# A change to a kernel

A Trainium2 kernel in Tile for eight cores. Each change is traced through the code before it is run; then its result is given, and at the end why.

## The inputs

From the reference program:

~~~python
kernel_name = 'mk_recurrent_d1_jaxref_r8_216fce'
_drawn_inputs = setup_float32
def setup_float32(seed: int=0):
    np.random.seed(seed)
    _w = jnp.asarray
    def _L0_attn_setup():
        import jax, jax.numpy as jnp
        import numpy as np
        B, T, C, H = (2, 256, 256, 16)
        HD = C // H
        BASE = 10000.0
        def _rope_tables(seq_len, d):
            p = jnp.arange(d // 2, dtype=jnp.float32)
            theta = jnp.power(BASE, -2.0 ** p / d)
            pos = jnp.arange(1, seq_len + 1, dtype=jnp.float32)[:, None]
            c = pos * theta
            ang = jnp.concatenate([c, c], axis=-1)
            return (jnp.cos(ang), jnp.sin(ang))
        def _rope(x):
            d = x.shape[-1]
            cos, sin = _rope_tables(x.shape[-2], d)
            half = d // 2
            x_rot = jnp.concatenate([-x[..., half:], x[..., :half]], axis=-1)
            return x * cos + x_rot * sin
        key = jax.random.key(0)
        k1, k2, k3 = jax.random.split(key, 3)
        x = jax.random.normal(k1, (B, T, C), dtype=jnp.float32)
        Wqkv = jax.random.normal(k2, (3 * C, C), dtype=jnp.float32) * 0.02
        bqkv = jnp.zeros((3 * C,), dtype=jnp.float32)
        Wo = jax.random.normal(k3, (C, C), dtype=jnp.float32) * 0.02
        bo = jnp.zeros((C,), dtype=jnp.float32)
        return {'x': x, 'Wqkv': Wqkv, 'bqkv': bqkv, 'Wo': Wo, 'bo': bo}
    _L0_attn_in = _L0_attn_setup()
    def _L0_ffn_setup():
        import math
        import jax, jax.numpy as jnp
        import numpy as np
        DIM = 256
        RANK = 8
        B, T = (4, 512)
        def _orthogonal(key, n):
            a = jax.random.normal(key, (n, n), dtype=jnp.float32)
            q, r = jnp.linalg.qr(a)
            q = q * jnp.sign(jnp.diagonal(r))[None, :]
            return q
        key = jax.random.key(0)
        kx, kf = jax.random.split(key)
        x = jax.random.normal(kx, (B, T, DIM), dtype=jnp.float32)
        fkeys = jax.random.split(kf, RANK)
        factors = jnp.stack([_orthogonal(fkeys[r], DIM) * (r + 1) ** (-0.5) for r in range(RANK)])
        bias = jnp.zeros((DIM,), dtype=jnp.float32)
        return {'x': x, 'factors': factors, 'bias': bias}
    _L0_ffn_in = _L0_ffn_setup()
    _d = {'L0_attn_x': _L0_attn_in['x'], 'L0_attn_Wqkv': _L0_attn_in['Wqkv'], 'L0_attn_bqkv': _L0_attn_in['bqkv'], 'L0_attn_Wo': _L0_attn_in['Wo'], 'L0_attn_bo': _L0_attn_in['bo'], 'L0_ffn_factors': _L0_ffn_in['factors'], 'L0_ffn_bias': _L0_ffn_in['bias']}
    _x0 = _d['L0_attn_x']
    _d['L0_attn_x'] = jax.random.normal(jax.random.fold_in(jax.random.key(0), 1), (4, 512, 256), dtype=_x0.dtype)
    del _x0
    return _d
def setup_float32(seed=0):
    import zlib
    import numpy as np
    out = dict(_drawn_inputs(seed))
    spreads = {'L0_attn_bqkv': (0.0, 0.754), 'L0_attn_bo': (0.0, 0.397), 'L0_ffn_bias': (0.0, 0.8)}
    factors = {'L0_attn_Wqkv': 8.0, 'L0_attn_Wo': 4.974}
    for name, (base, spread) in spreads.items():
        noise = np.random.default_rng([zlib.crc32(name.encode()), seed]).standard_normal(out[name].shape)
        drawn = base * np.exp(spread * noise) if base else spread * noise
        out[name] = jnp.asarray(drawn.astype(out[name].dtype))
    for name, factor in factors.items():
        out[name] = (out[name] * factor).astype(out[name].dtype)
    return out
def setup_inputs():
    return {k: jnp.asarray(v).astype(jnp.bfloat16) for k, v in setup_float32(0).items()}
~~~

## The kernel

This version passes the check below.

~~~python
import contextlib
import numpy as np
import ml_dtypes
import concourse.bass as bass
from concourse import mybir
from concourse.libnrt import PhysicalAddress, get_dma_mask_from_physical, logical_to_physical_core_id
F32 = mybir.dt.float32
BF = mybir.dt.bfloat16
F16 = mybir.dt.float16
AF = mybir.ActivationFunctionType
OP = mybir.AluOpType
AX = mybir.AxisListType
PSUM = bass.MemoryType.PSUM
POOL = mybir.EngineType.Pool
MROW = 22
def input_shard_spec():
    return {"L0_attn_x": (("core_a", "core_b"), None, None)}
def _consts():
    ident = np.eye(128)
    sel = np.zeros((128, 256))
    for h in range(8):
        base = (h // 4) * 128 + (h % 4) * 32
        for e in range(16):
            sel[h * 16 + e, base + e] = 1.0
        for d in range(8):
            sel[h * 16 + d + 8, base + 16 + d] = -1.0
            sel[h * 16 + d, base + 16 + d + 8] = 1.0
    for j in range(8):
        sel[:, 32 * j + MROW] = 0.0
    dup = np.zeros((128, 128))
    for a in range(128):
        for b in range(128):
            if a // 32 == b // 32 and a % 16 == b % 16 and a % 32 != MROW and b % 32 != MROW:
                dup[a, b] = 0.25
    neg = np.zeros((128, 4))
    neg[MROW::32, 2:] = -1.0
    p = np.arange(8, dtype=np.float32)
    theta = np.power(np.float32(10000.0), (-(np.float32(2.0) ** p) / np.float32(16))).astype(np.float32)
    pos = np.arange(1, 513, dtype=np.float32)[:, None]
    c = (pos * theta).astype(np.float32)
    ang = np.concatenate([c, c], axis=-1).astype(np.float64)
    tab = np.zeros((128, 512))
    for j in range(4):
        tab[32 * j:32 * j + 16] = np.cos(ang).T
        tab[32 * j + 16:32 * j + 32] = np.sin(ang).T
        tab[32 * j + MROW] = 1.0
    mains, masks, tabs = [], [], []
    def bands(row):
        mask = np.where(row[None, :] > row[:, None], -1.0e30, 0.0)
        m2 = np.tile(mask.reshape(4, 32, 128).transpose(1, 0, 2).reshape(32, 512), (4, 1))
        m1 = np.tile(mask.T.reshape(4, 32, 128).transpose(1, 0, 2).reshape(32, 512), (4, 1))
        return np.concatenate([m1, m2], axis=1)
    for par in range(2):
        row = np.concatenate([np.arange(par, 128, 2), np.arange(1 - par, 128, 2)])
        perm = np.zeros((128, 128))
        perm[row, np.arange(128)] = 1.0
        mains.append(np.concatenate([sel, perm, neg, ident, dup], axis=1))
        masks.append(bands(row))
        tb = tab.reshape(128, 4, 128).copy()
        tb[:, 1::2] = tb[:, 1::2][:, :, row]
        tabs.append(tb.reshape(128, 512))
    masks.append(bands(np.arange(128)))
    return np.stack(mains).astype(ml_dtypes.bfloat16), np.stack(masks).astype(ml_dtypes.bfloat16), np.stack(tabs).astype(np.float16)
def _peer(arm, r):
    base = arm.logical - arm.logical % 8
    phys = logical_to_physical_core_id(base + r, arm.node_id_4)
    here = int(arm) % 128
    return (PhysicalAddress.from_phys(phys, node_id=arm.node_id_4), get_dma_mask_from_physical(here, phys),
            bin(get_dma_mask_from_physical(phys, here)).count("1"))
def kernel(tc, ins, outs):
    nc = tc.nc
    x = ins["L0_attn_x"]
    wqkv, bqkv = ins["L0_attn_Wqkv"], ins["L0_attn_bqkv"]
    wo, bo = ins["L0_attn_Wo"], ins["L0_attn_bo"]
    fac, fb = ins["L0_ffn_factors"], ins["L0_ffn_bias"]
    out = outs[0]
    main_np, mask_np, tab_np = _consts()
    mask_d = nc.inline_tensor(mask_np, name="c_mask")
    main_d = nc.inline_tensor(main_np, name="c_main")
    tab_d = nc.inline_tensor(tab_np, name="c_tab")
    hp_g = nc.gpsimd.partition_id() % 2
    hp_s = nc.sync.partition_id() % 2
    hp_a = nc.scalar.partition_id() % 2
    with tc.tile_pool(name="sb", bufs=1) as sb, \
            tc.tile_pool(name="p1", bufs=2, space=PSUM) as pp1, \
            tc.tile_pool(name="p2", bufs=3, space=PSUM) as pp2, \
            tc.tile_pool(name="pym", bufs=1, space=PSUM) as pym:
        xr = sb.tile([128, 4, 256], BF, name="xr")
        cm = sb.tile([128, 644], BF, name="cm")
        mks = [sb.tile([128, 2, 4, 128], BF, name=f"mk{k}") for k in range(2)]
        wr = sb.tile([128, 3, 256], BF, name="wr")
        bcol = sb.tile([128, 4], BF, name="bcol")
        tab = sb.tile([128, 512], F16, name="tab")
        fr = sb.tile([128, 2, 8, 256], BF, name="fr")
        wor = sb.tile([128, 2, 2, 128], BF, name="wor")
        fbr = sb.tile([128, 256], BF, name="fbr")
        bor = sb.tile([128, 256], BF, name="bor")
        xq = sb.tile([128, 256], BF, name="xq")
        sel = cm[:, 0:256]
        perm = cm[:, 256:384]
        neg = cm[:, 384:388]
        ident = cm[:, 388:516]
        dup = cm[:, 516:644]
        ones = sb.tile([128, 128], BF, name="ones")
        half = sb.tile([128, 128], BF, name="half")
        mxp = [sb.tile([128, 2, 128], BF, name=f"mxp{t}") for t in range(4)]
        vt = sb.tile([128, 4, 8, 17], BF, name="vt")
        eps = sb.tile([128, 1], F32, name="eps")
        quarter = sb.tile([128, 128], BF, name="quarter")
        gat = {k: sb.tile([128, 8, 256], BF, name=f"gat{k}") for k in (1, 2, 0)}
        osum = {k: sb.tile([128, 4, 256], BF, name=f"osum{k}") for k in (2, 0)}
        yr = sb.tile([128, 2, 64], BF, name="yr")
        yt = sb.tile([128, 2, 2, 64], BF, name="yt")
        yf = {k: sb.tile([128, 128], BF, name=f"yf{k}") for k in (2, 0)}
        def wrow(s, cc):
            return wr[:, s, cc * 128:(cc + 1) * 128]
        wqk = sb.tile([128, 2, 2, 256], BF, name="wqk")
        wv = sb.tile([128, 2, 128], BF, name="wv")
        wot = sb.tile([128, 2, 256], BF, name="wot")
        bpos = sb.tile([128, 4], F32, name="bpos")
        xn = sb.tile([128, 4, 256], BF, name="xn")
        st = sb.tile([128, 4, 6], F32, name="st")
        mv = sb.tile([128, 4, 2], F32, name="mv")
        rs = sb.tile([128, 4], F32, name="rs")
        xnt = sb.tile([128, 2, 512], BF, name="xnt")
        xno = sb.tile([128, 2, 3, 128], BF, name="xno")
        qs = sb.tile([128, 2, 512], BF, name="qs")
        ks = sb.tile([128, 2, 512], BF, name="ks")
        qd = sb.tile([128, 2, 512], BF, name="qd")
        fsum = sb.tile([128, 2, 256], BF, name="fsum")
        th = sb.tile([128, 3, 256], F32, name="th")
        g2t = sb.tile([128, 3, 256], F32, name="g2t")
        xg = sb.tile([128, 256], F32, name="xg")
        zer = sb.tile([128, 512], BF, name="zer")
        ym = pym.tile([128, 512], F32, name="ym")
        qp2 = ym[:, 136:392]
        def fill(n_):
            for _ in range(n_):
                nc.tensor.matmul(ym[:], zer[:, 0:128], zer[:], start=True, stop=True)
        def fillq():
            nc.tensor.matmul(ym[:, 136:376], zer[:, 0:128], zer[:, 0:240], start=True, stop=True, skip_group_check=True)
        def fillw(ap, n_):
            for _ in range(n_):
                nc.tensor.matmul(ap, zer[:, 0:128], zer[:], start=True, stop=True, skip_group_check=True)
        def stat(t):
            nc.vector.bn_stats(st[:, t], xr[:, t])
        def aggr(t):
            nc.vector.bn_aggr(mv[:, t], st[:, t])
        def rstd(hf):
            hs = slice(2 * hf, 2 * hf + 2)
            nc.scalar.activation(rs[:, hs], mv[:, hs, 1], AF.Sqrt, bias=eps[:])
            nc.vector.reciprocal(rs[:, hs], rs[:, hs])
        def norm(t):
            nc.vector.tensor_scalar(xn[:, t], xr[:, t], mv[:, t, 0:1], rs[:, t:t + 1], OP.subtract, OP.mult)
        def xtr(hf):
            xp = pp2.tile([128, 2, 256], F32, tag="s2", name="xp")
            for t in range(2):
                for cc in range(2):
                    nc.tensor.matmul(xp[:, cc, t * 128:(t + 1) * 128], xn[:, 2 * hf + t, cc * 128:(cc + 1) * 128], perm if t else ident, start=True, stop=True)
            c = slice(256 * hf, 256 * hf + 256)
            nc.scalar.copy(xnt[:, :, c], xp[:])
        def wtr(s):
            pw = pp2.tile([128, 2, 256], F32, tag="s2", name="pw")
            for cc in range(2):
                nc.tensor.matmul(pw[:, cc], wrow(s, cc), sel, start=True, stop=True)
            nc.scalar.copy(wqk[:, s], pw[:])
        def proj(s, hf):
            c = slice(256 * hf, 256 * hf + 256)
            if hf == 0:
                pj = pp1.tile([128, 2, 512], F32, tag="s1", name="pj")
            else:
                pj = pp2.tile([128, 2, 256], F32, tag="s2", name="pj")
            pjs = [pj[:, g, 0:256] for g in range(2)]
            for g in range(2):
                for cc in range(2):
                    nc.tensor.matmul(pjs[g], wqk[:, s, cc, g * 128:(g + 1) * 128], xnt[:, cc, c],
                                     start=(cc == 0), stop=(cc == 1))
            return pjs
        def rope(s, hf, pjs):
            c = slice(256 * hf, 256 * hf + 256)
            dst = (qs, ks)[s]
            for g in range(2):
                nc.vector.scalar_tensor_tensor(dst[:, g, c], pjs[g], bpos[:, 2 * s + g:2 * s + g + 1], tab[:, c], OP.add, OP.mult)
        def rope1(s, pjs):
            dst = (qs, ks)[s]
            for g in range(2):
                qf = sb.tile([128, 256], F32, name=f"qf{s}{g}")
                nc.scalar.activation(qf[:], pjs[g], AF.Identity, bias=bpos[:, 2 * s + g:2 * s + g + 1])
                nc.gpsimd.tensor_tensor(dst[:, g, 256:512], qf[:], tab[:, 256:512], OP.mult)
        def double(hf, g):
            c = slice(256 * hf, 256 * hf + 256)
            qdp = pp2.tile([128, 256], F32, tag="s2", name="qdp")
            nc.tensor.matmul(qdp[:], dup, qs[:, g, c], start=True, stop=True)
            nc.scalar.copy(qd[:, g, c], qdp[:])
        def vproj(hf):
            vps = pp2.tile([128, 2, 128], F32, tag="s2", name="vps")
            for kl in range(2):
                kb = 2 * hf + kl
                for cc in range(2):
                    nc.tensor.matmul(vps[:, kl], xnt[:, cc, kb * 128:(kb + 1) * 128], wv[:, cc], start=(cc == 0), stop=(cc == 1))
            nc.scalar.copy(vt[:, 2 * hf:2 * hf + 2, :, 0:16], vps[:].rearrange("p k (h d) -> p k h d", h=8))
        def fadd():
            fa = sb.tile([128, 2, 4, 256], F32, name="fa")
            fb2 = sb.tile([128, 2, 2, 256], F32, name="fb2")
            nc.gpsimd.tensor_tensor(fa[:], fr[:, :, 0:4], fr[:, :, 4:8], OP.add)
            nc.gpsimd.tensor_tensor(fb2[:], fa[:, :, 0:2], fa[:, :, 2:4], OP.add)
            nc.gpsimd.tensor_tensor(fsum[:], fb2[:, :, 0], fb2[:, :, 1], OP.add)
        def gate0():
            sc = float(1.0 / np.sqrt(8.0))
            for cc in range(2):
                xv_ = xnt[:, cc].rearrange("p (h c q) -> p h c q", h=2, c=2)
                nc.gpsimd.tensor_scalar(xno[:, cc, 0].rearrange("p (h q) -> p h q", h=2), xv_[:, :, 1, 0:64], sc, None, OP.mult)
                nc.gpsimd.tensor_scalar(xno[:, cc, 1:3], xv_[:, :, 0], sc, None, OP.mult)
        def gate1(b0, nb):
            hps = pp2.tile([128, nb, 256], F32, tag="s2", name="hps")
            for k in range(nb):
                for cc in range(2):
                    nc.tensor.matmul(hps[:, k], xno[:, cc, b0 + k], fsum[:, cc], start=(cc == 0), stop=False)
                nc.tensor.matmul(hps[:, k], ones[:], fbr[:], start=False, stop=True)
            nc.scalar.activation(th[:, b0:b0 + nb], hps[:], AF.Tanh, scale=0.5)
            nc.vector.scalar_tensor_tensor(g2t[:, b0:b0 + nb], th[:, b0:b0 + nb], 1.0, hps[:], OP.add, OP.mult)
        def wotr():
            wps = pp2.tile([128, 2, 256], BF, tag="s2", name="wps")
            for cc in range(2):
                for rb in range(2):
                    nc.tensor.transpose(wps[:, cc, rb * 128:(rb + 1) * 128], wor[:, rb, cc], ident)
            nc.scalar.mul(wot[:], wps[:], 0.5)
        def gate2():
            cps = pp2.tile([128, 256], F32, tag="s2", name="cps")
            for cc in range(2):
                nc.tensor.matmul(cps[:], bcol[:, 2 + cc:3 + cc].to_broadcast([128, 128]), wot[:, cc], start=(cc == 0), stop=False)
            nc.tensor.matmul(cps[:], half[:], bor[:], start=False, stop=True)
            nc.vector.tensor_tensor(xg[:], g2t[:, 0], cps[:], OP.mult)
            nc.gpsimd.tensor_tensor(xg[:], xg[:], xq[:], OP.add)
        units = [(1, (0, 1)), (3, (0,)), (3, (1,)), (2, (0,)), (2, (1,)), (0, (0, 1))]
        n = len(units)
        pairs = [(i, p) for i in range(n) for p in range(2)]
        s1t, s2t, qd2, pts, ybs = {}, {}, {}, {}, {}
        ybase = {1: 0, 3: 376, 2: 0, 0: 376}
        def yvw(t):
            return ym[:, ybase[t]:ybase[t] + 136].rearrange("p (h d) -> p h d", h=8)
        def S1(m):
            i, p = pairs[m]
            t, gs = units[i]
            nk = 128 * (t + 1)
            ps = s1t[m] = pp1.tile([128, 2, 512], F32, tag="s1", name="s1")
            for gi, g in enumerate(gs):
                for j in (2 * p, 2 * p + 1):
                    r = slice(32 * j, 32 * j + 32)
                    nc.tensor.matmul(ps[:, j % 2, gi * nk:gi * nk + nk], qd[r, g, 128 * t:128 * t + 128], ks[r, g, 0:nk],
                                     start=(gi == 0), stop=True, skip_group_check=True)
        def band(dst, mk_, j, which, r):
            pr = slice(32 * j, 32 * j + 32)
            nc.tensor.matmul(dst[:, 32 * r:32 * r + 32], mk_[pr, which, r], ident[pr, 32 * j:32 * j + 32],
                             start=False, stop=True, skip_group_check=True)
        def M1(m):
            i, p = pairs[m]
            t, gs = units[i]
            for gi in range(len(gs)):
                c0 = 128 * (t + 1) * gi + 128 * t
                for r in range(4):
                    for jl in range(2):
                        band(s1t[m][:, jl, c0:c0 + 128], mks[1 - t % 2], 2 * p + jl, 0, r)
        def red(m):
            i, p = pairs[m]
            t, gs = units[i]
            nk, ng = 128 * (t + 1), len(gs)
            mo = mxp[t][:, gs[0]:gs[0] + ng].rearrange("p g (j e) -> p j g e", e=32)[:, 2 * p:2 * p + 2, :, MROW]
            nc.vector.tensor_reduce(mo, s1t[m][:, :, 0:ng * nk].rearrange("p j (g k) -> p j g k", g=ng), AX.X, OP.max)
        def qmax(i):
            t, gs = units[i]
            ng = len(gs)
            for gi, g in enumerate(gs):
                o_ = qp2[:, gi * 128:gi * 128 + 128]
                nc.tensor.matmul(o_, dup, qs[:, g, 128 * t:128 * t + 128], start=True, stop=False)
                nc.tensor.matmul(o_, mxp[t][:, g], ident, start=False, stop=True)
            qd2[i] = sb.tile([128, ng, 128], BF, name=f"qd2{i}")
            qo, qi = qd2[i][:].rearrange("p g q -> p (g q)"), qp2[:, 0:128 * ng]
            if i == 0:
                nc.vector.tensor_copy(qo, qi)
            else:
                nc.scalar.copy(qo, qi)
            pts[i] = sb.tile([128, 4, ng, 128 * (t + 1)], BF, name=f"pt{i}")
        def S2(m):
            i, p = pairs[m ^ 1]
            t, gs = units[i]
            nk = 128 * (t + 1)
            js = (2 * p, 2 * p + 1)
            for j in js:
                s2t[i, j] = pp2.tile([128, 512], F32, tag="s2", name="s2")
            for gi, g in enumerate(gs):
                for kb in range(t + 1):
                    for j in js:
                        r = slice(32 * j, 32 * j + 32)
                        c0 = gi * nk + 128 * kb
                        nc.tensor.matmul(s2t[i, j][:, c0:c0 + 128], ks[r, g, kb * 128:(kb + 1) * 128], qd2[i][r, gi, :],
                                         start=(gi == 0 and kb == 0), stop=True, skip_group_check=True)
        def M2(m):
            i, p = pairs[m ^ 1]
            t, gs = units[i]
            nk = 128 * (t + 1)
            for gi in range(len(gs)):
                c0 = gi * nk + 128 * t
                for r in range(4):
                    for j in (2 * p, 2 * p + 1):
                        band(s2t[i, j][:, c0:c0 + 128], mks[1 - t % 2], j, 1, r)
        def ex(m, jl):
            i, p = pairs[m ^ 1]
            t, gs = units[i]
            j = 2 * p + jl
            w = 128 * (t + 1) * len(gs)
            nc.scalar.activation(pts[i][:, j].rearrange("p g k -> p (g k)"), s2t[i, j][:, 0:w], AF.Exp)
        def pv(m):
            i, p = pairs[m ^ 1]
            t, gs = units[i]
            for j in (2 * p, 2 * p + 1):
                for gi, g in enumerate(gs):
                    for kb in range(t + 1):
                        nc.tensor.matmul(yvw(t)[:, 4 * g + j, :], pts[i][:, j, gi, kb * 128:(kb + 1) * 128], vt[:, kb, 4 * g + j, :],
                                         start=(kb == 0), stop=(kb == t), skip_group_check=True)
        def fin1a(t):
            yc = sb.tile([128, 8, 17], F32, name=f"yc{t}")
            nc.scalar.copy(yc[:], yvw(t))
            return yc
        def fin1n(t, yc):
            rl = sb.tile([128, 8], F32, name=f"rl{t}")
            nc.vector.reciprocal(rl[:], yc[:, :, 16])
            yb = ybs[t] = sb.tile([128, 8, 16], BF, name=f"yb{t}")
            nc.vector.tensor_tensor(yb[:], yc[:, :, 0:16], rl[:].unsqueeze(2).to_broadcast([128, 8, 16]), OP.mult)
        def fin1b(t):
            ytp = ym[:, 264:328].bitcast(BF)
            nc.tensor.transpose(ytp, ybs[t][:].rearrange("p h d -> p (h d)"), ident)
            if t % 2:
                nc.scalar.copy(yt[:, :, t // 2, :], ytp.rearrange("p (a b) -> p a b", a=2))
            else:
                nc.vector.tensor_copy(yf[t][:], ytp)
        def exch(cc_):
            for arm in tc.SwitchCoreId([POOL], n=128):
                me = arm.logical % 8
                to, dmask, n_in = _peer(arm, me ^ 1)
                cc_.remote_dma(yr[:], yt[:, 1], remote_sem=cc_.sems[3], pid=to.pnc, routing_id=to.rid, dma_engine_mask=dmask)
                cc_.wait_inc(cc_.sems[3], n_in, acquire=[yr[:]])
        def fin2o():
            sps = pp2.tile([128, 256], F32, tag="s2", name="sps")
            nc.tensor.matmul(sps[:], yt[:, 0].rearrange("p a b -> p (a b)"), wot[:, 0], start=True, stop=False)
            nc.tensor.matmul(sps[:], yr[:].rearrange("p a b -> p (a b)"), wot[:, 1], start=False, stop=True)
            tmp = sb.tile([128, 256], F32, name="tmp1")
            nc.vector.tensor_tensor(tmp[:], sps[:], g2t[:, 0], OP.mult)
            nc.vector.tensor_tensor(gat[1][:, 0, :], tmp[:], xg[:], OP.add)
        spss = {}
        def pre(t):
            sps = spss[t] = pp2.tile([128, 256], F32, tag="s2", name="sps")
            nc.tensor.matmul(sps[:], bcol[:, 2:3].to_broadcast([128, 128]), wot[:, 0], start=True, stop=False)
            nc.tensor.matmul(sps[:], quarter[:], bor[:], start=False, stop=False)
        def fin2e(t):
            nc.tensor.matmul(spss[t][:], yf[t][:], wot[:, 0], start=False, stop=True)
        def fin2v(t):
            sps = spss[t]
            tmp = sb.tile([128, 256], F32, name=f"tmp{t}")
            nc.vector.tensor_tensor(tmp[:], sps[:], g2t[:, 1 + t // 2], OP.mult)
            nc.vector.scalar_tensor_tensor(gat[t][:, 0, :], xr[:, t], 0.5, tmp[:], OP.mult, OP.add)
        def gather(k, cc_):
            for arm in tc.SwitchCoreId([POOL], n=128):
                me = arm.logical % 8
                to, dmask, _ = _peer(arm, 0)
                if me == 0:
                    cc_.wait_inc(cc_.sems[k], sum(_peer(arm, r)[2] for r in range(1, 8)), acquire=[gat[k][:]])
                else:
                    cc_.remote_dma(gat[k][:, me, :], gat[k][:, 0, :], remote_sem=cc_.sems[k], pid=to.pnc, routing_id=to.rid,
                                   dma_engine_mask=dmask)
        def store_o():
            ov = out.rearrange("b (h c2 q hh) c -> h c2 q b hh c", h=2, c2=2, hh=2)
            for h in range(2):
                nc.sync.dma_start(out=ov[h, 1], in_=gat[1][64 * h:64 * h + 64].rearrange("p (b hh) c -> p b hh c", hh=2))
        def store_e(t):
            gv = gat[t][:].rearrange("p (b two) c -> p b two c", two=2)
            ov = out.rearrange("b (t p) c -> t p b c", p=128)
            for h in range(2):
                b_ = slice(2 * h, 2 * h + 2)
                nc.vector.tensor_tensor(osum[t][:, b_], gv[:, b_, 0], gv[:, b_, 1], OP.add)
                nc.sync.dma_start(out=ov[t][:, b_], in_=osum[t][:, b_])
        ENG = mybir.EngineType
        es = contextlib.ExitStack()
        with es:
            es.enter_context(tc.manual_schedule(engines={ENG.PE, ENG.Activation, ENG.DVE, ENG.Pool}))
            xv = x.rearrange("one (t p) c -> p (one t) c", p=128)
            nc.sync.dma_start(out=xr[:, 0:2], in_=xv[:, 0:2])
            nc.sync.dma_start(out=xr[:, 2:4], in_=xv[:, 2:4])
            wv_ = wqkv.rearrange("(s two p) c -> p s two c", two=2, p=128)
            nc.sync.dma_start(out=wr[:], in_=wv_[:, :, bass.ds(hp_s, 1), :].rearrange("p s o c -> p s (o c)"))
            nc.scalar.preload_act_table(AF.Sqrt)
            mds = main_d[bass.ds(hp_s, 1), :, :].rearrange("o p c -> p (o c)")
            md = main_d[bass.ds(hp_a, 1), :, :].rearrange("o p c -> p (o c)")
            nc.scalar.dma_start(out=cm[:, 0:516], in_=md[:, 0:516])
            bv_ = bqkv.rearrange("(s two p) -> p s two", two=2, p=128)
            nc.scalar.dma_start(out=bcol[:, 0:3], in_=bv_[:, :, bass.ds(hp_a, 1)].rearrange("p s o -> p (s o)"), allow_slow_non_contiguous=True)
            nc.scalar.dma_start(out=tab[:], in_=tab_d[bass.ds(hp_a, 1), :, :].rearrange("o p c -> p (o c)"))
            nc.sync.dma_start(out=cm[:, 516:644], in_=mds[:, 516:644])
            nc.sync.dma_start(out=mks[0][:], in_=mask_d[bass.ds(hp_s, 1), :, :].rearrange("o p (a r k) -> p (o a) r k", a=2, r=4))
            fv = fac.rearrange("r (cc p) e -> p cc r e", p=128)
            for k in range(2):
                for cc in range(2):
                    nc.sync.dma_start(out=fr[:, cc, 4 * k:4 * k + 4], in_=fv[:, cc, 4 * k:4 * k + 4])
            for cc in range(2):
                wo_ = wo.rearrange("(r p) (two c) -> p r two c", p=128, two=2)[:, :, bass.ds(hp_s if cc == 0 else 1 - hp_s, 1), :]
                nc.sync.dma_start(out=wor[:, :, cc, :], in_=wo_.rearrange("p r o c -> p r (o c)"))
            nc.sync.dma_start(out=mks[1][:], in_=mask_d[2].rearrange("p (a r k) -> p a r k", a=2, r=4))
            nc.vector.memset(zer[:], 0.0)
            nc.vector.memset(eps[:], 1e-5)
            for t in (1, 3, 2, 0):
                nc.vector.memset(mxp[t][:], 0.0)
            nc.gpsimd.memset(vt[:, :, :, 16:17], 1.0)
            nc.gpsimd.memset(fbr[:], 0.0)
            nc.gpsimd.memset(bor[:], 0.0)
            nc.gpsimd.memset(ones[:], 1.0)
            nc.gpsimd.memset(half[:], 0.5)
            nc.gpsimd.memset(quarter[:], 0.25)
            for k in (1, 2, 0):
                nc.gpsimd.memset(gat[k][:].bitcast(F32), 0.0)
            cc_ = es.enter_context(tc.collective(
                replica_groups=[list(range(8))],
                shared_outs=[gt[:] for gt in gat.values()] + [yr[:]], sems=4))
            fill(8)
            stat(0)
            stat(1)
            aggr(0)
            aggr(1)
            nc.scalar.activation(rs[:, 0:2], mv[:, 0:2, 1], AF.Sqrt, bias=eps[:])
            stat(2)
            nc.vector.reciprocal(rs[:, 0:2], rs[:, 0:2])
            norm(0)
            norm(1)
            xp0 = pp2.tile([128, 2, 256], F32, tag="s2", name="xp")
            for t in range(2):
                for cc in range(2):
                    nc.tensor.matmul(xp0[:, cc, t * 128:(t + 1) * 128], xn[:, t, cc * 128:(cc + 1) * 128], perm if t else ident, start=True, stop=True)
            wtr(0)
            stat(3)
            aggr(2)
            aggr(3)
            nc.scalar.activation(rs[:, 2:4], mv[:, 2:4, 1], AF.Sqrt, bias=eps[:])
            nc.vector.tensor_copy(xnt[:, :, 0:256], xp0[:])
            nc.vector.reciprocal(rs[:, 2:4], rs[:, 2:4])
            nc.gpsimd.dma_start(out=bcol[:, 3:4], in_=bqkv.rearrange("(s two p) -> p s two", two=2, p=128)[:, 2, bass.ds(1 - hp_g, 1)],
                                allow_slow_non_contiguous=True)
            for h in range(2):
                nc.gpsimd.dma_start(
                    out=xq[64 * h:64 * h + 64],
                    in_=x.rearrange("one (h c2 q hh) c -> h q (one c2) hh c", h=2, c2=2, hh=2)[h][:, 1, bass.ds(hp_g, 1), :].rearrange("q o c -> q (o c)"))
            nc.gpsimd.dma_start(out=fbr[0:1, :], in_=fb[:].unsqueeze(0))
            nc.gpsimd.dma_start(out=bor[0:1, :], in_=bo[:].unsqueeze(0))
            norm(2)
            norm(3)
            bps = ym[:, 400:404]
            wtr(1)
            for s in range(2):
                for g in range(2):
                    nc.tensor.matmul(bps[:, 2 * s + g:2 * s + g + 1], sel[:, g * 128:(g + 1) * 128],
                                     bcol[:, s:s + 1], start=True, stop=True)
            nc.vector.tensor_tensor(bpos[:], bps, neg, OP.add)
            pj = proj(0, 0)
            rope(0, 0, pj)
            xtr(1)
            pj = proj(1, 0)
            pvw = pp2.tile([128, 2, 128], BF, tag="s2", name="pvw")
            for cc in range(2):
                nc.tensor.transpose(pvw[:, cc], wrow(2, cc), ident)
            double(0, 0)
            nc.scalar.copy(wv[:], pvw[:])
            pjb = proj(0, 1)
            double(0, 1)
            nc.scalar.preload_act_table(AF.Exp)
            rope(1, 0, pj)
            rope(0, 1, pjb)
            S1(0)
            M1(0)
            red(0)
            pj = proj(1, 1)
            rope1(1, pj)
            S1(1)
            M1(1)
            red(1)
            double(1, 0)
            double(1, 1)
            gate0()
            fadd()
            vproj(0)
            wotr()
            S1(2)
            M1(2)
            qmax(0)
            red(2)
            vproj(1)
            S1(3)
            M1(3)
            red(3)
            LA = 4
            ends = {1: 1, 5: 3, 9: 2, 11: 0}
            for m in range(12):
                i, p = pairs[m]
                if m == 0:
                    S2(m)
                    M2(m)
                    fillw(ym[:], 2)
                if m + LA < 12:
                    S1(m + LA)
                if m > 0:
                    S2(m)
                    M2(m)
                if m + LA < 12:
                    M1(m + LA)
                    red(m + LA)
                ex(m, 0)
                if m == 0:
                    fillw(ym[:], 2)
                elif m < 11:
                    fillq()
                if m > 0:
                    pv(m - 1)
                    if m - 1 in ends:
                        k = ends[m - 1]
                        fin1n(k, fin1a(k))
                ex(m, 1)
                if p == 0 and i + 1 < n:
                    qmax(i + 1)
                if m == 5:
                    gate1(0, 2)
                if m == 6:
                    gate2()
                if m == 8:
                    gate1(2, 1)
                if m - 2 in ends:
                    fin1b(ends[m - 2])
                    if m - 2 == 5:
                        exch(cc_)
                if m == 9:
                    fin2o()
                    gather(1, cc_)
                if m == 11:
                    pre(2)
                    fin2e(2)
                    pre(0)
            pv(11)
            fin1n(0, yvw(0))
            fin2v(2)
            gather(2, cc_)
            fin1b(0)
            fin2e(0)
            fin2v(0)
            gather(0, cc_)
            store_o()
            store_e(2)
            store_e(0)
~~~

## The check

Each version is built for the chip and then run in the instruction-level simulator with its race detector on. The run must end, and the outputs must be finite and agree with the reference within bounds. A version can fail by a data race, a semaphore race, a deadlock, NaN or inf, wrong values, a read of memory that it has not written, or a refusal by the build. The simulator fills memory that was never written with NaN and refuses most reads of bytes that still belong to an earlier tile. Tile gives a tile its slot at its first write; tiles of one tag take their slots in the order in which the code first writes them, while other ready work may be reordered; a deadlock over slots is found when the kernel is built.

## Change 1, to the kernel above

~~~diff
--- before.py
+++ after.py
@@ -12,6 +12,7 @@
 AX = mybir.AxisListType
 PSUM = bass.MemoryType.PSUM
 POOL = mybir.EngineType.Pool
+SC = float(1.0 / np.sqrt(8.0))
 MROW = 22
 def input_shard_spec():
     return {"L0_attn_x": (("core_a", "core_b"), None, None)}
@@ -101,7 +102,7 @@
         neg = cm[:, 384:388]
         ident = cm[:, 388:516]
         dup = cm[:, 516:644]
-        ones = sb.tile([128, 128], BF, name="ones")
+        rt8 = sb.tile([128, 128], BF, name="rt8")
         half = sb.tile([128, 128], BF, name="half")
         mxp = [sb.tile([128, 2, 128], BF, name=f"mxp{t}") for t in range(4)]
         vt = sb.tile([128, 4, 8, 17], BF, name="vt")
@@ -123,7 +124,6 @@
         mv = sb.tile([128, 4, 2], F32, name="mv")
         rs = sb.tile([128, 4], F32, name="rs")
         xnt = sb.tile([128, 2, 512], BF, name="xnt")
-        xno = sb.tile([128, 2, 3, 128], BF, name="xno")
         qs = sb.tile([128, 2, 512], BF, name="qs")
         ks = sb.tile([128, 2, 512], BF, name="ks")
         qd = sb.tile([128, 2, 512], BF, name="qd")
@@ -205,19 +205,16 @@
             nc.gpsimd.tensor_tensor(fa[:], fr[:, :, 0:4], fr[:, :, 4:8], OP.add)
             nc.gpsimd.tensor_tensor(fb2[:], fa[:, :, 0:2], fa[:, :, 2:4], OP.add)
             nc.gpsimd.tensor_tensor(fsum[:], fb2[:, :, 0], fb2[:, :, 1], OP.add)
-        def gate0():
-            sc = float(1.0 / np.sqrt(8.0))
-            for cc in range(2):
-                xv_ = xnt[:, cc].rearrange("p (h c q) -> p h c q", h=2, c=2)
-                nc.gpsimd.tensor_scalar(xno[:, cc, 0].rearrange("p (h q) -> p h q", h=2), xv_[:, :, 1, 0:64], sc, None, OP.mult)
-                nc.gpsimd.tensor_scalar(xno[:, cc, 1:3], xv_[:, :, 0], sc, None, OP.mult)
+        def rows(cc, k):
+            v = xnt[:, cc].rearrange("p (h c q) -> p h c q", h=2, c=2)
+            return v[:, :, 1, 0:64] if k == 0 else v[:, k - 1, 0, :]
         def gate1(b0, nb):
             hps = pp2.tile([128, nb, 256], F32, tag="s2", name="hps")
             for k in range(nb):
                 for cc in range(2):
-                    nc.tensor.matmul(hps[:, k], xno[:, cc, b0 + k], fsum[:, cc], start=(cc == 0), stop=False)
-                nc.tensor.matmul(hps[:, k], ones[:], fbr[:], start=False, stop=True)
-            nc.scalar.activation(th[:, b0:b0 + nb], hps[:], AF.Tanh, scale=0.5)
+                    nc.tensor.matmul(hps[:, k], rows(cc, b0 + k), fsum[:, cc], start=(cc == 0), stop=False)
+                nc.tensor.matmul(hps[:, k], rt8[:], fbr[:], start=False, stop=True)
+            nc.scalar.activation(th[:, b0:b0 + nb], hps[:], AF.Tanh, scale=0.5 * SC)
             nc.vector.scalar_tensor_tensor(g2t[:, b0:b0 + nb], th[:, b0:b0 + nb], 1.0, hps[:], OP.add, OP.mult)
         def wotr():
             wps = pp2.tile([128, 2, 256], BF, tag="s2", name="wps")
@@ -230,7 +227,7 @@
             for cc in range(2):
                 nc.tensor.matmul(cps[:], bcol[:, 2 + cc:3 + cc].to_broadcast([128, 128]), wot[:, cc], start=(cc == 0), stop=False)
             nc.tensor.matmul(cps[:], half[:], bor[:], start=False, stop=True)
-            nc.vector.tensor_tensor(xg[:], g2t[:, 0], cps[:], OP.mult)
+            nc.vector.scalar_tensor_tensor(xg[:], cps[:], SC, g2t[:, 0], OP.mult, OP.mult)
             nc.gpsimd.tensor_tensor(xg[:], xg[:], xq[:], OP.add)
         units = [(1, (0, 1)), (3, (0,)), (3, (1,)), (2, (0,)), (2, (1,)), (0, (0, 1))]
         n = len(units)
@@ -333,7 +330,7 @@
             if t % 2:
                 nc.scalar.copy(yt[:, :, t // 2, :], ytp.rearrange("p (a b) -> p a b", a=2))
             else:
-                nc.vector.tensor_copy(yf[t][:], ytp)
+                (nc.vector.tensor_copy if t else nc.scalar.copy)(yf[t][:], ytp)
         def exch(cc_):
             for arm in tc.SwitchCoreId([POOL], n=128):
                 me = arm.logical % 8
@@ -345,7 +342,7 @@
             nc.tensor.matmul(sps[:], yt[:, 0].rearrange("p a b -> p (a b)"), wot[:, 0], start=True, stop=False)
             nc.tensor.matmul(sps[:], yr[:].rearrange("p a b -> p (a b)"), wot[:, 1], start=False, stop=True)
             tmp = sb.tile([128, 256], F32, name="tmp1")
-            nc.vector.tensor_tensor(tmp[:], sps[:], g2t[:, 0], OP.mult)
+            nc.vector.scalar_tensor_tensor(tmp[:], sps[:], SC, g2t[:, 0], OP.mult, OP.mult)
             nc.vector.tensor_tensor(gat[1][:, 0, :], tmp[:], xg[:], OP.add)
         spss = {}
         def pre(t):
@@ -357,7 +354,7 @@
         def fin2v(t):
             sps = spss[t]
             tmp = sb.tile([128, 256], F32, name=f"tmp{t}")
-            nc.vector.tensor_tensor(tmp[:], sps[:], g2t[:, 1 + t // 2], OP.mult)
+            nc.vector.scalar_tensor_tensor(tmp[:], sps[:], SC, g2t[:, 1 + t // 2], OP.mult, OP.mult)
             nc.vector.scalar_tensor_tensor(gat[t][:, 0, :], xr[:, t], 0.5, tmp[:], OP.mult, OP.add)
         def gather(k, cc_):
             for arm in tc.SwitchCoreId([POOL], n=128):
@@ -412,7 +409,9 @@
             nc.gpsimd.memset(vt[:, :, :, 16:17], 1.0)
             nc.gpsimd.memset(fbr[:], 0.0)
             nc.gpsimd.memset(bor[:], 0.0)
-            nc.gpsimd.memset(ones[:], 1.0)
+            hi = float(ml_dtypes.bfloat16(1 / SC))
+            nc.gpsimd.memset(rt8[0:32], hi)
+            nc.gpsimd.memset(rt8[32:128], 1 / SC - hi)
             nc.gpsimd.memset(half[:], 0.5)
             nc.gpsimd.memset(quarter[:], 0.25)
             for k in (1, 2, 0):
@@ -447,7 +446,7 @@
                 nc.gpsimd.dma_start(
                     out=xq[64 * h:64 * h + 64],
                     in_=x.rearrange("one (h c2 q hh) c -> h q (one c2) hh c", h=2, c2=2, hh=2)[h][:, 1, bass.ds(hp_g, 1), :].rearrange("q o c -> q (o c)"))
-            nc.gpsimd.dma_start(out=fbr[0:1, :], in_=fb[:].unsqueeze(0))
+            nc.gpsimd.dma_start(out=fbr[0:33:32, :], in_=fb[:].unsqueeze(0).to_broadcast([2, 256]))
             nc.gpsimd.dma_start(out=bor[0:1, :], in_=bo[:].unsqueeze(0))
             norm(2)
             norm(3)
@@ -482,7 +481,6 @@
             red(1)
             double(1, 0)
             double(1, 1)
-            gate0()
             fadd()
             vproj(0)
             wotr()
@@ -513,8 +511,10 @@
                 ex(m, 0)
                 if m == 0:
                     fillw(ym[:], 2)
-                elif m < 11:
+                elif m < 12:
                     fillq()
+                    if m in (9, 11):
+                        fillq()
                 if m > 0:
                     pv(m - 1)
                     if m - 1 in ends:
~~~

### Trace

1. The diff, hunk by hunk.
 - `SC = float(1.0 / np.sqrt(8.0))` at module level.
 - Tile `ones` becomes `rt8`, the same [128,128] bf16.
 - Tile `xno` (1536 bytes per partition) is dropped.
 - `gate0` goes; `rows(cc, k)` returns views of `xnt`. `gate1` uses them as the stationary operand, uses `rt8` for the bias, and scales Tanh by `0.5 * SC`.
 - `gate2`, `fin2o`, `fin2v`: `tensor_tensor` becomes `scalar_tensor_tensor` with `SC`.
 - `fin1b`: the copy to `yf[0]` moves from VectorE to ScalarE.
 - Memsets: `rt8[0:32]` and `rt8[32:128]` on Pool.
 - The bias DMA fills `fbr[0:33:32, :]`.
 - The `gate0()` call goes.
 - `fillq` also runs at m = 11, and twice at m = 9 and m = 11; it writes columns 136:376 of the `ym` bank.
 No semaphore, PSUM pool tag or PSUM tile shape changes.

2. Names. `SC` comes after `import numpy as np`. The diff replaces the uses of `ones` (`gate1`, the memset) and of `xno` (`gate0`, `gate1`). Two other constants in use, `half[:]` and `quarter[:]`, are both still memset. No dangling name remains.

3. Do `rows` pick the columns that `xno` held? `xnt[:, cc]` has 512 columns as h2, c2, q128, so strides are 256, 128, 1. For k = 0, `v[:, :, 1, 0:64]` is columns 128..191 and 384..447, in the order that `xno[:, cc, 0]` stored by h. For k = 1, `v[:, 0, 0, :]` is 0..127, tile 0. For k = 2, `v[:, 1, 0, :]` is 256..383, tile 2. The old `xno[:, cc, 1:3]` was `xv_[:, :, 0]`, the same two blocks. `fin2v` reads `g2t[:, 1 + t // 2]`: index 1 for t = 0 and 2 for t = 2. The indices agree.

4. Is the k = 0 stationary operand legal? It is [128, 2, 64], strides 256 and 1, 128 columns in all. Dim 0 is the partition with a step of one row, and the later dims step along the partition, which is the form the Trainium skill's SBUF page gives for an operand. Output `hps[:, 0]` has 128 partitions, so the column count matches. Whether the builder takes a stationary view with two free dims is not shown; the hardware form has room for it. This is left as a small risk.

5. Who writes `xnt` before `gate1(0, 2)` at m = 5? Columns 0:256 come from `nc.vector.tensor_copy(xnt[:, :, 0:256], xp0[:])` and 256:512 from `xtr(1)`, both long before the loop. `xnt` is a single tile with no later writer. TensorE now waits on those writers rather than on Pool; Tile makes the wait. `fsum` still comes from `fadd()`, which only moves earlier in the Pool order.

6. Algebra. Let z be the true gate input. `hps` was z, from `xno` scaled by SC plus 1.0 times the bias. Now it is the unscaled product plus the `rt8` term. With `fbr` rows 0 and 32 both holding the bias, that term is `hi` + (1/SC − hi), near sqrt(8), times the bias, so `hps` = z/SC. Tanh takes 0.5·SC·hps = 0.5z. `g2t` = (tanh+1)·z/SC. Are all readers corrected? `gate2` has `cps[:], SC, g2t[:, 0]`, `fin2o` has `sps[:], SC, g2t[:, 0]`, `fin2v` has `sps[:], SC, g2t[:, 1 + t // 2]`. No fourth reader is printed. Each `SC` cancels exactly once.

7. Precision of `rt8`. bf16 steps by 1/64 between 2 and 4, so `hi` = 181/64 = 2.828125 and the rest is about 0.000302, which bf16 holds to under one percent. Dropping the rounding of `xno` to bf16 brings no new loss.

8. Is every byte of `rt8` and `fbr` written? `rt8[0:32]` and `rt8[32:128]` together make 128 partitions. `nc.gpsimd.memset(fbr[:], 0.0)` covers all of `fbr` before the DMA overwrites rows 0 and 32. Rows 1..31 and 33..127 give finite times zero. No NaN can enter.

9. Is the memset of 96 partitions from partition 32 legal? It starts on a quadrant boundary and writes bf16 in SBUF, which GpSimd may write; core k serves partitions 16k..16k+15, so cores 2..7 work. The Trainium skill does not say whether a start at partition 32 limits the count. No printed line accesses a compute operand of this form before. This is the main open point for a build refusal, and it stays open.

10. The DMA `fbr[0:33:32, :]` gives partitions 0 and 32, two rows of 256. The source `fb[:].unsqueeze(0).to_broadcast([2, 256])` matches that shape and the dtype is bf16 on both sides. The destination names each element once, and a repeated source is allowed by the DMA page. The partition step sits in dim 0, where the page says the DGE takes partitions from. The bias pair closes as written.

11. Engine rules for the new `scalar_tensor_tensor` calls: `cps` or `sps` is the one PSUM tensor, `g2t` and the output are SBUF fp32, and `SC` is an immediate. VectorE may take one PSUM input, so each is legal.

12. Extra `fillq`: does it destroy live data? At m = 9 the columns 136:376 last held `qp2` of `qmax(5)`, written at m = 8 and read by `nc.vector.tensor_copy(qo, qi)`; the old single `fillq` at m = 9 already follows that read, and the second only repeats zeros. At m = 11 nothing needs these columns: `fin1b(2)` writes 264:328 later in the same trip. The y of tile 0 starts at 376, just outside 136:376, and the y of tile 2 is 0:136.

13. `start=True` clears the written bits of the whole bank. Does that break an open group? At m = 11 `fillq` sits between `pv(9)` (issued at m = 10) and `pv(10)`. Every `pv` group for unit 5 has t = 0, one matmul with `start` and `stop` both true. At m = 9, `pv(7)` is complete and `pv(8)` opens its own groups with `kb == 0`. The `qmax` pair is issued together. No group spans a fill.

14. Waits and cycles. The fills at m = 11 must wait for the reads of `ym` by `fin1a(2)` on ScalarE at m = 10, which need `pv(9)`, already ahead on TensorE. `ex(11, 0)` needs only S2 and M2, issued before the fills. `fin1b(0)` on ScalarE waits for its transpose, and `fin2e(0)` waits for that copy; ScalarE has no earlier entry that waits on `fin2e(0)`. There is no cycle. A bank conflict in `ym` is held off by Tile's bank tracking.

15. Slots of tag s2 are unaltered: `hps` and `sps` keep shape and first-write order. SBUF use falls by the removed `xno`.

16. Weighing. Data flow, scaling, written bytes, fill positions and queue order all close. The riskiest new access is `rt8[32:128]`, with the two-dim stationary `v[:, :, 1, 0:64]` next; the first has no closing rule, while the second fits the operand form. The value side is closed by the three `SC` multiplies. The forecast is a pass, with a build refusal as the chief alternative.

Verdict before the run: it passes the check (chance of passing: 66 in 100).

### Result

The version was refused by the build.

~~~text
AssertionError: Memset output 0 (rt8_124) accesses 96 partitions starting at partition 32; an SBUF/PSUM operand of a non-DMA instruction must start at partition 0 (up to 128 partitions), 64 (up to 64) or 32 or 96 (up to 32)
~~~

## Trying a fix

Step 9 left open whether a start at partition 32 limits the count. The message settles it: `rt8[32:128]` is 96 partitions from 32, where at most 32 are allowed. The small value must arrive through a full memset from partition 0, followed by `hi` on `rt8[0:32]`.

~~~diff
--- before.py
+++ after.py
@@ -411,6 +411,6 @@
             nc.gpsimd.memset(bor[:], 0.0)
             hi = float(ml_dtypes.bfloat16(1 / SC))
+            nc.gpsimd.memset(rt8[:], 1 / SC - hi)
             nc.gpsimd.memset(rt8[0:32], hi)
-            nc.gpsimd.memset(rt8[32:128], 1 / SC - hi)
             nc.gpsimd.memset(half[:], 0.5)
             nc.gpsimd.memset(quarter[:], 0.25)
~~~

Both memsets now start at partition 0, with 128 and 32 partitions. Tile orders the overlapping writes, so row 0 ends as `hi` and row 32 as the remainder, and every byte is written. The refusal may have hidden a later one: `rows(cc, 0)` has two free dims as a stationary operand, and the two-row DMA into `fbr[0:33:32, :]` is new. The operand form and DMA rules favour both, so a pass is likelier. Chance of passing: 82 in 100.

The patched version was refused by the build.

~~~text
AssertionError: matmul: the stationary operand (lhsT) lowers to [[1024, 128], [256, 2], [1, 64]], which must be a [K, M] pattern with exactly one free dimension (got 3 dims including the partition dim); slice or rearrange lhsT so its free dims merge (the compiler back end: "RHS AP can only have one free dimension")
~~~

### A second try, on top of the first

The first fault is gone: the `rt8` memsets build, and a fault they hid now shows. In `gate1(0, 2)`, `rows(cc, 0)` returns `v[:, :, 1, 0:64]`. Its two runs of 64 columns start at 128 and 384, which is the message's `[256, 2], [1, 64]`; after 64 elements the next run is 256 away, not 64, so no view merges them. The old `xno[:, cc, 0]` was dense, and replacing it in `gate1` set this off. Rows 1 and 2 have one free dim each. A repair must supply 128 dense columns for k = 0 only. A Pool copy of that block alone, unscaled, does so; splitting the matmul by output halves would also do, but needs an output at a new start partition.

~~~diff
--- before.py
+++ after.py
@@ -125,4 +125,5 @@
         rs = sb.tile([128, 4], F32, name="rs")
         xnt = sb.tile([128, 2, 512], BF, name="xnt")
+        xodd = sb.tile([128, 2, 128], BF, name="xodd")
         qs = sb.tile([128, 2, 512], BF, name="qs")
         ks = sb.tile([128, 2, 512], BF, name="ks")
@@ -206,7 +207,10 @@
             nc.gpsimd.tensor_tensor(fb2[:], fa[:, :, 0:2], fa[:, :, 2:4], OP.add)
             nc.gpsimd.tensor_tensor(fsum[:], fb2[:, :, 0], fb2[:, :, 1], OP.add)
+        def pack():
+            for cc in range(2):
+                v = xnt[:, cc].rearrange("p (h c q) -> p h c q", h=2, c=2)
+                nc.gpsimd.tensor_copy(xodd[:, cc].rearrange("p (h q) -> p h q", h=2), v[:, :, 1, 0:64])
         def rows(cc, k):
-            v = xnt[:, cc].rearrange("p (h c q) -> p h c q", h=2, c=2)
-            return v[:, :, 1, 0:64] if k == 0 else v[:, k - 1, 0, :]
+            return xodd[:, cc] if k == 0 else xnt[:, cc, 256 * k - 256:256 * k - 128]
         def gate1(b0, nb):
             hps = pp2.tile([128, nb, 256], F32, tag="s2", name="hps")
@@ -482,4 +486,5 @@
             double(1, 0)
             double(1, 1)
+            pack()
             fadd()
             vproj(0)
~~~

Every stationary operand of `gate1` now has one free dim of 128 columns. `pack()` reads `xnt` after both its writers and runs on Pool before `gate1`, where `gate0` stood, with the views that `gate0` used. `xodd` takes 512 bytes per partition against the 1536 of the dropped `xno`. Scaling is unchanged, since the copy is unscaled. The remaining risks are the two-row bias DMA and the added fills, neither shown by a full run yet. Chance of passing: 88 in 100.

The patched version passed the check.

The run confirms both repairs together in the simulator; the patched version was not run on a chip. They cure both faults for the check. Given up is the direct read of `xnt` for k = 0: `pack()` costs two Pool copies and 512 bytes per partition. "must arrive through a full memset" is false: memsets of `rt8[32:64]` and `rt8[64:128]` are legal too. "must supply 128 dense columns" is too strong: one constant-step free dim is enough.

## Why change 1 failed

Both rules come from the build's messages. The allowed length of a compute operand depends on its start partition, and outside DoubleRow a matmul's stationary operand may have only one free dimension once its free dims have merged. Before the change, `nc.gpsimd.memset(ones[:], 1.0)` started at partition 0, and `gate0` packed the two column blocks into one row of `xno`, so neither rule was touched.

On a chip. The build refuses this version, so no program exists and nothing reaches a chip.

The trace in hindsight. Step 9 stood on the right line and called it the main open point, but did not decide it. It argued that cores 2..7 would work. The cores of a Pool compute instruction are counted from the operand's start partition, so that map does not hold here, and which cores work does not settle which slices the build takes.

Step 4 held the second fault. It asked whether the builder takes two free dims, then left that as a small risk because "the hardware form has room for it". The general operand form did not settle the narrower rule for a stationary operand. Writing out the strides 256 and 1 with the counts 2 and 64 shows that the dims cannot merge.

Step 16 weighed both open points as a pass and ranked the stationary view as the safer one. The forecast of the first try again took the operand form to favour the view, and its run refuted that.

Step 12 names the wrong reader at m = 9: `qmax` uses `nc.vector.tensor_copy(qo, qi)` only for i = 0, so the columns that `qmax(5)` writes at m = 8 are read by `nc.scalar.copy(qo, qi)` on ScalarE. Its conclusion stands, since that read also comes before the fills of m = 9.

To carry over. When a compute instruction gets a partition slice that does not start at 0, check its start and its count: 32 or 96 allow up to 32 partitions, 64 allows up to 64, and no other start is allowed. Filling the whole tile first and overwriting the low block avoids an overlong slice. When a packed copy gives way to a view as the stationary operand, write out its steps and counts: the free dims have to merge into one.
